# A change to a kernel

A Trainium2 kernel in raw Bass. Each change is traced through the code before it is run; then its result is given, and at the end why.

## The inputs

From the reference program:

~~~python
kernel_name = 'mk_conv_seq_d4_conv_nchw512_r2_53d69e'
~~~

The reference program's inputs, by name, type and shape:

~~~text
x: float32 [8, 256, 32, 32]
L0_conv_concepts: float32 [128, 32]
L0_conv_w_theta: float32 [32, 256]
L0_conv_w_phi: float32 [32, 256]
L0_conv_w_g: float32 [32, 256]
L0_conv_w_o: float32 [256, 32]
L0_conv_gamma_sa: float32 []
L0_conv_gamma_moca: float32 []
L1_conv_conv_w: float32 [10, 256]
L1_conv_conv_b: float32 [10]
L1_conv_lin1_w: float32 [40, 10]
L1_conv_lin2_w: float32 [10, 40]
L1_conv_gamma: float32 [1]
L2_conv_gn_scale: float32 [256]
L2_conv_gn_bias: float32 [256]
L2_conv_w_qkv: float32 [768, 256]
L2_conv_b_qkv: float32 [768]
L2_conv_w_proj: float32 [256, 256]
L2_conv_b_proj: float32 [256]
L3_conv_norm_w: float32 [256]
L3_conv_norm_b: float32 [256]
L3_conv_qkv_w: float32 [768, 256]
L3_conv_qkv_b: float32 [768]
L3_conv_proj_w: float32 [256, 256]
L3_conv_proj_b: float32 [256]
~~~

## The kernel

This version passes the check below. Parts that the changes do not touch are left out, as marked.

~~~python
from contextlib import ExitStack
import concourse.bass as bass
from concourse import mybir
B, C, N, P = 8, 256, 1024, 128
CT = C // P
HALF = 512
MT = N // P
D = 32
H = P // D
K = 10
STEPS = 2 * MT
EXPS = H * STEPS
SLOTS = 7
TILES_HALF = MT // 2
# ... lines 15 to 24 left out
P_COLS = CT * C
W3_COLS = CT * 3 * C
PAIRS = 8
TOK = 8
QUARTER = N // 4
UNITS = 8
POOL_HEADS = 7
FRONT_UNITS = ((0,), (1,), (2,), (3,), (4,), (5, 6), (7,), ())
class Tally:
    def __init__(self):
        self.k = 0
    def add(self, n=1):
        self.k += n
        return self.k
    def now(self):
        return self.k
class Ring:
    def __init__(self):
        self.free, self.step = list(range(SLOTS)), []
    def place(self):
        if self.step:
            return self.step.pop(0)
        self.free.append(self.free.pop(0))
        return self.free[-1]
    def skip(self, n):
        for _ in range(n):
# ... lines 51 to 58 stand in the diff
            if not self.free:
                self.free.append(held.pop(0))
            self.step.append(self.free.pop(0))
            return self.step[-1]
        for _ in range(H):
            held.append(take())
        for job in jobs:
            for n in range(places(job, single)):
                slot = take()
                held.insert(2 * n + 1 if job[0] == "max" else len(held), slot)
        self.free += held
def places(job, single):
    if job[0] == "v":
        return 2 if single else 1
    return {"max": 2, "late": 2, "stats": 0, "negate": 0, "apply": 0, "reread": 0, "concepts": 4, "softmax": 0, "turn": 4,
            "classes": 2, "norms": 2, "pool": 0, "regate": 0, "write": 4}.get(job[0], 1)
def wait(eng, sem, value):
    if value > 0:
        eng.wait_ge(sem, value)
QK_ORDER = ((1, 0), (0, 0), (1, 1), (0, 1))
def maxima(half):
    return [("max", half, n) for n in range(4 * TILES_HALF)]
# ... lines 81 to 83 left out
    for half in range(2):
# ... lines 85 to 119 left out
ENTRY = ([(1, ("apply",))] + list(zip((2, 3, 5, 7, 8, 10, 11, 12), (("front", _n) for _n in range(UNITS))))
         + [(MT + 1, ("stats", 0, 2)), (MT + 3, ("stats", 1, 2)), (MT + 5, ("gn", 0, 2)), (MT + 7, ("gn", 1, 2))])
def after_jobs():
    jobs = window_jobs(nxt=False, side=[(3, ("spread", -1))] + list(zip(AFTER_AT, AFTER)))
# ... lines 124 to 137 left out
def program(nc, x, w_l0, w_o, w_o_t, concepts, concepts_t, gammas, conv_w, conv_wt, conv_b, lin1_t, lin2_t,
# ... lines 139 to 144 left out
    with ctx:
        def sb(name, shape, dt=f32):
            return ctx.enter_context(nc.sbuf_tensor(name, shape, dt))
        def sem(name):
            return ctx.enter_context(nc.semaphore(name))
# ... lines 150 to 179 left out
        WP_ALL = WREG2[:, 0:P_COLS + CT]
        WP = WP_ALL[:, 0:P_COLS].rearrange("p (t c) -> p t c", t=CT)
        BP = WP_ALL[:, P_COLS:P_COLS + CT]
# ... lines 183 to 193 left out
        def exps(s, pair):
            return PR[:, (2 * s + pair) % 8, :]
# ... lines 196 to 226 left out
        WO = sb("WO", [P, H, C])
# ... lines 228 to 269 left out
        RING_SUM, RING_LAST = 6, 5
        FRONT = RB[:, 0, :]
        CP = [SUM[:, C * n:C * n + C].rearrange("p (r j g) -> p r j g", r=PAIRS, j=4) for n in range(2)]
# ... lines 273 to 277 left out
        SC = [WO[:, n, :].rearrange("p (r j g) -> p r j g", r=PAIRS, j=4) for n in range(2)]
# ... lines 279 to 287 left out
        ring_free = sem("ring_free")
# ... lines 289 to 296 left out
        half_kept = sem("half_kept")
# ... lines 298 to 305 left out
        x_out = sem("x_out")
        xin_in = sem("xin_in")
        xres_in = sem("xres_in")
        wqk_in = sem("wqk_in")
        wv_in = sem("wv_in")
        wp_in = sem("wp_in")
        gn_ready = sem("gn_ready")
        var_ready = sem("var_ready")
        pool_gn = sem("pool_gn")
        xn_ready = sem("xn_ready")
        y_ready = sem("y_ready")
        y_out = sem("y_out")
        w3_in = sem("w3_in")
        masks_in = sem("masks_in")
        masked = sem("masked")
        consts3 = sem("consts3")
        qk_full3 = sem("qk_full3")
        qk_kept3 = sem("qk_kept3")
        v_full3 = sem("v_full3")
        v_kept3 = sem("v_kept3")
        s_full3 = sem("s_full3")
        s_used3 = sem("s_used3")
        s_ready3 = sem("s_ready3")
        e_done3 = sem("e_done3")
        p_ready3 = sem("p_ready3")
        p_in3 = sem("p_in3")
        pv_pool3 = sem("pv_pool3")
        pv_dve3 = sem("pv_dve3")
        p_kept3 = sem("p_kept3")
        o_ready3 = sem("o_ready3")
        tr_done3 = sem("tr_done3")
        ot_done3 = sem("ot_done3")
        block = ctx.enter_context(nc.Block())
        def iteration(i, window):
            u = 2 * i + 2
            last = isinstance(i, int) and i == B - 1
            first = isinstance(i, int) and i == 0
            window(u, 0, window_jobs(post=not first, gn=True, ahead=int(first), trail=not first), i)
            window(u + 1, 1, window_jobs(nxt=not last, ahead=0 if last else 2, side=ENTRY if last else ()), i)
        TILES = MT * B
        P_DMAS = PAIRS
        def tokens(n):
            i = n % MT
            first = QUARTER * (i % 4) + P * (i // 4)
            return slice(first, first + P)
        def super_tile(ap, st):
            return ap.rearrange("p (j u) -> p j u", u=QUARTER)[:, :, P * st:P * st + P]
        def xn3(b):
            return X[:, 0] if b % 2 else XN
        def quarters(ap):
            return ap.rearrange("p (j u) -> p j u", u=P)
        @block.sync
        def _(sp):
# ... lines 359 to 398 left out
                else:
                    wait(sp, y_ready, i)
                    load(out_d[i - 1], XRES, y_out)
                wait(sp, y_out, 16 * i)
                load(XRES, out_d[i], xres_in)
            for i in range(B):
                sp_iteration(i)
            def load_xres(b):
                for t in range(CT):
                    load(XRES3[b % 2][t], out_d[b, :, t], xres_in)
            def next_xin(b):
                if b == 1:
                    sp.wait_ge(xn_ready, CT * (B + 1))
                else:
                    sp.wait_ge(v_full3, MT * (b - 1))
                load(xn3(b), out_d[b], xin_in)
            def share(b, st):
                S = 2 * b + st
                sp.wait_ge(p_ready3, S + 1)
                if b > 0:
                    sp.wait_ge(pv_pool3, MT * (b - 1) + 4 * st + 4)
                    sp.wait_ge(p_kept3, 2 * (b - 1) + st + 1)
                for pair in range(PAIRS):
                    load(PTK[2 * TOK * pair:2 * TOK * pair + 2 * TOK, st].rearrange("t h j g -> t (h j g)"),
                         SC[st][:, pair].rearrange("p j g -> p (j g)"), p_in3)
            def store(b):
                sp.wait_ge(y_ready, B + b + 1)
                for t in range(CT):
                    load(out_d[b, :, t], XRES3[b % 2][t], y_out)
            next_xin(1)
            for b in range(B):
# ... lines 430 to 439 stand in the diff
                if b < B - 2:
                    next_xin(b + 2)
                share(b, 0)
                if b > 1:
                    sp.wait_ge(y_out, 16 * (B + CT * (b - 1)))
                    load_xres(b)
                share(b, 1)
                if b > 0:
                    store(b - 1)
            store(B - 1)
            sp.wait_ge(y_out, 16 * (B + CT * B))
        @block.tensor
        def _(pe):
            ring = Ring()
            drained, exped, kept = Tally(), Tally(), Tally()
            held, flipped, kept_qk = {}, {}, {}
            pe_need = Tally()
            mm = nc.tensor.matmul
            def fill(reader, tally, back):
                slot = ring.place()
                if slot in held:
                    wait(pe, *held[slot])
                held[slot] = (reader, tally.now() - back)
                return RING[slot]
            def fill_until(reader, value):
                slot = ring.place()
                if slot in held:
                    wait(pe, *held[slot])
                held[slot] = (reader, value)
                return RING[slot]
            def bank():
                drained.add()
                return fill(ring_free, drained, 0)
            def all_read():
                wait(pe, ring_free, drained.now())
# ... lines 475 to 482 left out
            def qk_l0(g, which, half):
                placed_l0(g, which, half)
                kept_qk[g, which, half] = drained.now()
# ... lines 486 to 492 left out
            def max_scores(u, par, half, n):
                keys, t, pair = n // (2 * TILES_HALF), n // 2 % TILES_HALF, n % 2
                if n % (2 * TILES_HALF) == 0:
                    wait(pe, ring_free, max(kept_qk[u, 0, half], kept_qk[u, 1, keys]))
                first = HALF * half + P * t
                for h in (2 * pair, 2 * pair + 1):
# ... lines 499 to 501 left out
            def flip(u, half):
# ... lines 503 to 506 left out
                flipped[half] = drained.now()
            def scores(u, par, s):
                half, mt = s // MT, s % MT
                if mt == 0:
                    wait(pe, ring_free, max(kept_qk[u, 0, half], kept_qk[u, 1, 0], kept_qk[u, 1, 1]))
# ... lines 512 to 527 left out
                if mt == 0:
                    wait(pe, ring_free, flipped[half])
# ... lines 530 to 533 left out
            def values(u, par, s):
                half, mt = s // MT, s % MT
                if mt == 0:
                    wait(pe, half_kept, 2 * (2 * u + half) - 1)
# ... lines 538 to 545 left out
            def sums(n):
                kept.add(2)
                dst = fill(half_kept, kept, 0)
# ... lines 549 to 567 left out
            def qk_product(u, which, half, batch, unit):
# ... lines 569 to 576 left out
                kept_qk[u, which, half] = drained.now()
            def group_sums(k, batch):
                dst = bank()
                wait(pe, gn_ready, 2 * batch + k + 1)
                mm(dst[:, 0:CT], GROUP, MV[:, :, 0] if k == 0 else S2[:, :],
                   start=True, stop=True).then_inc(ring_full, 1)
            def output_product(o, half, batch):
                dst = bank()
                if o == 0:
                    pe.wait_ge(wp_in, 16)
                    wait(pe, norm_done, 2 * (2 * batch + 4) - 1 + half)
                for t in range(CT):
                    last = mm(dst, WP[:, t, P * o:P * o + P], OH[t][half],
                              start=(t == 0), stop=(t == CT - 1))
                last.then_inc(ring_full, 1)
# ... lines 592 to 594 left out
            def front_qk(b, unit):
                which, pair = unit // 4, unit % 4
# ... lines 597 to 606 left out
                for h in (2 * pair, 2 * pair + 1):
# ... lines 608 to 618 left out
            def first_values(n):
                dst = (AV[:, :], FRONT)[n % 2]
                if n == 0:
                    pe.wait_ge(consts3, 1)
                    pe.wait_ge(half_kept, 2 * (2 * (2 * B + 2)) - 1)
# ... lines 624 to 631 left out
            def window(u, par, jobs, i):
                for s in range(STEPS):
                    ring.begin(jobs[s], i is None)
# ... lines 635 to 637 left out
                    for job in jobs[s][:len(jobs[s]) - len(behind)] + [("values",)] + behind:
# ... lines 639 to 665 left out
                        elif job[0] == "gn":
                            group_sums(job[1], i + job[2])
                        elif job[0] == "post":
                            output_product(*job[1:], i - 1)
# ... lines 670 to 758 left out
            def prepare(jobs):
                for job in jobs:
                    if job[0] == "gn":
                        group_sums(job[1], 0)
# ... lines 763 to 784 left out
            ring.reset()
# ... lines 786 to 795 left out
            ring.reset()
            for i in range(B):
                iteration(i, window)
            def scores3(b, st):
                pe.wait_ge(qk_kept3, 2 * UNITS * (b + 1))
                wait(pe, s_used3, 2 * b + st)
                for j in range(4):
                    mm(S4[:, j, :], MA[:, :], MB[:, :], start=True, stop=False, skip_group_check=True)
                for g in range(2 * PAIRS):
                    cg, pair = g % 2, g // 2
                    for j in range(4):
                        first = P * st + 2 * TOK * pair + TOK * cg
                        row = slice(D * j, D * j + D)
                        last = mm(S4[64 * cg:64 * cg + 64, j, 64 * pair:64 * pair + 64],
                                  QD[b % 2][row, first:first + TOK, :].rearrange("p t h -> p (t h)"),
                                  KD[b % 2][row, :, first:first + TOK],
                                  start=False, stop=True, skip_group_check=True)
                last.then_inc(s_full3, 1)
            def transpose3(n):
                pe.wait_ge(o_ready3, n + 1)
                wait(pe, ot_done3, n)
                pe.wait_ge(v_kept3, min(TILES, n + MT + 5))
                for t in range(CT):
                    last = nc.tensor.transpose(AV[:, P * t:P * t + P],
                                               O3[n % 2][:, P * t:P * t + P], IDENT)
                last.then_inc(tr_done3, 1)
            def project3(b, st, o):
                pe.wait_ge(ot_done3, MT * b + 4 * st + 4)
                dst = bank()
                for t in range(CT):
                    last = mm(quarters(dst), WP3[:, t, P * o:P * o + P], super_tile(OT[:, t, :], st),
                              start=(t == 0), stop=(t == CT - 1))
                last.then_inc(ring_full, 1)
            for reader, value in held.values():
                wait(pe, reader, value)
# ... lines 831 to 840 stand in the diff
                    if b < B - 1:
                        for unit in FRONT_UNITS[k]:
# ... lines 843 to 862 stand in the diff
        def _(act):
            cs = Tally()
            ring = Ring()
            def keep_values(u, par, half):
                wait(act, av_done, STEPS * u + MT * (half + 1))
                wait(act, norm_done, 2 * u + half)
                nc.scalar.activation(OH[par][half], AV[:, :], ACT.Copy).then_inc(half_kept, 1)
            def keep_sums(n):
                wait(act, half_done, n + 1)
                wait(act, norm_done, n)
                nc.scalar.activation(RC[:, :], RING[ring.place()], ACT.Copy).then_inc(half_kept, 1)
                wait(act, half_kept, 2 * n + 2)
                act.dma_start(R16[:, :],
                              RC[0:P:D, :].rearrange("h (p c) -> h p c", p=D)).then_inc(sums_in, 16)
            def return_inverse(n):
                wait(act, inverted, n + 1)
                act.dma_start(RC[0:P:D, :].rearrange("h (p c) -> h p c", p=D),
                              R16[:, :]).then_inc(inverse_in, 16)
            def apply3(batch):
                wait(act, pool_gn, 4 * (batch + 1))
                src = XIN if batch == B else xn3(batch - B)
                for t in range(CT):
                    nc.scalar.activation(xn3(batch - B)[:, t], src[:, t], ACT.Identity, bias=GB[:, t:t + 1],
                                         scale=GA[:, t:t + 1]).then_inc(xn_ready, 1)
            def keep_qk(b, unit, bank):
                which, pair = unit // 4, unit % 4
                act.wait_ge(qk_full3, UNITS * b + unit + 1)
                for h in (2 * pair, 2 * pair + 1):
# ... lines 891 to 905 left out
            def window(u, par, jobs, i):
                early = par == 1 and i is None
                for s in range(STEPS):
                    ring.begin(jobs[s], i is None)
# ... lines 910 to 913 left out
                    for h in range(H):
                        pair, one = h // 2, h % 2
                        wait(act, st_full, EXPS * u + H * s + h + 1)
                        if one == 0:
                            prior = s - 4
                            wait(act, av_done, STEPS * u + prior + 1)
                            if prior % MT in POOL_TILES:
                                wait(act, pool_used, 2 * POOL_SUMS * (2 * u + prior // MT)
                                     + 2 * max(POOL_TILES.index(prior % MT) - 1, 0) + pair + 1)
                            else:
                                wait(act, half_done, 2 * u + prior // MT + 1)
                        nc.scalar.activation(exps(s, pair)[:, HALF * one:HALF * one + HALF],
                                             RING[ring.place()], ACT.Exp,
                                             scale=1.0 if i is None else float(D) ** -0.5
                                             ).then_inc(exp_done, 1)
                    for job in jobs[s]:
                        if job[0] == "sums":
                            keep_sums(2 * u - 1 + s // MT)
                        elif job[0] == "front":
                            keep_qk(0, job[1], RING[ring.place()])
                        elif job[0] == "apply":
                            apply3(B)
                        else:
                            ring.skip(places(job, i is None))
# ... lines 938 to 947 left out
                    nc.scalar.activation(E[g], E[g], ACT.Exp).then_inc(act_done, 1)
                elif stage[0] == "norms":
                    act.wait_ge(cs_ready, cs.add())
                    nc.scalar.activation(NRM[g], NRM[g], ACT.Sqrt).then_inc(act_done, 1)
                elif stage[0] == "gates":
                    act.wait_ge(cs_ready, cs.add())
                    nc.scalar.activation(ZE[:, :], ZE[:, :], ACT.Sigmoid).then_inc(act_done, 1)
            act.wait_ge(cs_ready, cs.add())
            nc.scalar.activation(RWS[:, :], RW[:, :], ACT.Sqrt).then_inc(act_done, 1)
            window(0, 0, window_jobs(trail=False, single=True), None)
            window(1, 1, after_jobs(), None)
            keep_values(1, 1, 1)
            keep_sums(3)
            return_inverse(3)
            for stage in AFTER:
                after(1, stage)
            ring.reset()
            for i in range(B):
                iteration(i, window)
            def exp3(b, st):
                act.wait_ge(s_ready3, 2 * b + st + 1)
                nc.scalar.activation(CP[st], CP[st], ACT.Exp,
                                     scale=float(D) ** -0.5).then_inc(e_done3, 1)
            def keep_p(b, st):
                act.wait_ge(p_in3, 16 * P_DMAS * (2 * b + st + 1))
                wait(act, pv_dve3, MT * b + 4 * st)
                nc.scalar.activation(CPV[st], PTK[:, st, POOL_HEADS:NHEAD], ACT.Copy).then_inc(p_kept3, 1)
            def keep_o(n):
                act.wait_ge(tr_done3, n + 1)
                nc.scalar.activation(OT[:, :, tokens(n)],
                                     AV[:, 0:C].rearrange("p (t q) -> p t q", t=CT),
                                     ACT.Copy).then_inc(ot_done3, 1)
            ring.only(RING_LAST)
            keep_values(2 * B + 1, 1, 1)
            keep_first(0, AV[:, :])
# ... lines 983 to 997 stand in the diff
                    if b < B - 1:
                        for unit in FRONT_UNITS[k]:
                            keep_qk(b + 1, unit, FRONT)
                    if 0 <= n < TILES:
                        keep_o(n)
                    if b < B - 1:
                        keep_v(b + 1, k)
                    if b < B - 2 and k == (6 if b else 7):
                        apply3(B + b + 2)
        @block.gpsimd
        def _(pool):
            gn = Tally()
            def norm_factors(batch, scale, bias):
                wait(pool, var_ready, batch + 1)
                def link(ins):
                    ins.then_inc(pool_gn, 1)
                    wait(pool, pool_gn, gn.add())
                link(nc.gpsimd.tensor_tensor(RSTD[:, :], VE[:, :], MHALF[:, :], ALU.pow))
                link(nc.gpsimd.tensor_tensor(GA[:, :], RSTD[:, :], scale, ALU.mult))
                link(nc.gpsimd.tensor_tensor(GT[:, :], MG[:, :], GA[:, :], ALU.mult))
                link(nc.gpsimd.tensor_tensor(GB[:, :], bias, GT[:, :], ALU.subtract))
            def norm_apply(batch):
                pool.wait_ge(wqk_in, 16)
                norm_factors(batch, GNS, GNB)
                for t in range(CT):
                    nc.gpsimd.tensor_scalar(XN[:, t], XIN[:, t], GA[:, t:t + 1], GB[:, t:t + 1],
                                            ALU.mult, ALU.add).then_inc(xn_ready, 1)
            def window(u, par, jobs, i):
                for s in range(STEPS):
                    half, mt = s // MT, s % MT
                    if mt in POOL_TILES[1:]:
                        rank = POOL_TILES.index(mt)
                        for pair in range(2):
                            wait(pool, exp_done, EXPS * u + H * s + 2 * pair + 2)
                            if rank == 1:
                                wait(pool, half_done, 2 * u + half)
                                so_far = exps(s - 1, pair)
                            else:
                                wait(pool, pool_used, 2 * POOL_SUMS * (2 * u + half) + 2 * (rank - 2)
                                           + pair + 1)
                                so_far = ACC[:, pair, :]
                            nc.gpsimd.tensor_tensor(ACC[:, pair, :], so_far, exps(s, pair),
                                                    ALU.add).then_inc(pool_used, 1)
                    if jobs and ("gn", 1, 1) in jobs[s]:
                        if i < B - 1:
                            norm_apply(i + 1)
                        else:
                            pool.wait_ge(w3_in, 16 * 2)
                            norm_factors(B, GNS3, GNB3)
            nc.gpsimd.memset(MHALF[:, :], -0.5)
            window(0, 0, None, None)
            window(1, 1, None, None)
            norm_apply(0)
            for i in range(B):
                iteration(i, window)
            def products(n):
                b, i = n // MT, n % MT
                st, j = i // 4, i % 4
                pool.wait_ge(p_in3, 16 * P_DMAS * (2 * b + st + 1))
                pool.wait_ge(v_kept3, n + 1)
                wait(pool, o_ready3, n - 1)
                heads = slice(0, POOL_HEADS)
                grid = [P, POOL_HEADS, D, NHEAD]
                nc.gpsimd.tensor_tensor(
                    PV[n % 2].rearrange("p (h d g) -> p h d g", h=NHEAD, d=D)[:, heads],
                    PTK[:, st, heads, j, :].unsqueeze(2).broadcast_to(grid),
                    VC[b % 2][i].rearrange("p (g d) -> p d g", d=D).unsqueeze(1).broadcast_to(grid),
                    ALU.mult).then_inc(pv_pool3, 1)
            norm_factors(B + 1, GNS3, GNB3)
            pool.wait_ge(av_done, STEPS * (2 * B + 2))
            for b in range(B + 1):
                for k in range(MT):
                    n = MT * b + k - 3
                    if b < B - 2 and k == (6 if b else 7):
                        norm_factors(B + b + 2, GNS3, GNB3)
                    if 0 <= n < TILES:
                        products(n)
        @block.vector
        def _(dve):
            ring = Ring()
            drained = Tally()
            steps = Tally()
            acts = Tally()
            def link(ins):
                ins.then_inc(dve_step, 1)
                dve.wait_ge(dve_step, steps.add())
            def bank():
                wait(dve, ring_full, drained.add())
                return RING[ring.place()]
            def own():
                dve.wait_ge(ring_free, drained.now())
            def split_qk(bias, which, half, par):
# ... lines 1090 to 1092 left out
                nc.vector.scalar_tensor_tensor(out=LO[par][:, which, cols], in0=src, scalar=bias,
                                               in1=HI[par][:, which, cols].bitcast(f32), op0=ALU.add,
                                               op1=ALU.subtract).then_inc(ring_free, 1)
            def keep_v(u, par, part, bias):
                src, n = bank(), 4
                wait(dve, av_done, STEPS * (u - 1))
                nc.vector.tensor_tensor(VT[par][:, n * part:n * part + n, :],
                                        src[:, 0:P * n].rearrange("p (m c) -> p m c", c=P),
                                        bias.unsqueeze(1).broadcast_to([P, n, P]),
                                        ALU.add).then_inc(ring_free, 1)
                own()
                dve.sem_inc(v_ready, 1)
            def keep_v_l0(u, part):
                nc.vector.tensor_copy(ENC[:, :], bank()).then_inc(ring_free, 1)
                keep_v(u, u, part, ZB[:, :])
            def row_max(half, n):
                keys, t, pair = n // (2 * TILES_HALF), n // 2 % TILES_HALF, n % 2
                for h in (2 * pair, 2 * pair + 1):
                    nc.vector.tensor_reduce(out=MX[:, h, t, keys:keys + 1], in_=bank(), op=ALU.max,
                                            axis=AX.X).then_inc(ring_free, 1)
# ... lines 1113 to 1116 left out
            def flip(half):
                src = bank()
                grid = [P, TILES_HALF, P]
                nc.vector.tensor_tensor(NMR[:, half, :].rearrange("p (t q) -> p t q", q=P),
                                        src[:, 0:P].unsqueeze(1).broadcast_to(grid),
                                        PICK.unsqueeze(2).broadcast_to(grid), ALU.mult).then_inc(ring_free, 1)
            def invert(n):
                wait(dve, half_kept, 2 * (n + 1))
                wait(dve, sums_in, 16 * (n + 1))
                nc.vector.reciprocal(R16[:, :], R16[:, :]).then_inc(inverted, 1)
            def normalise(par, half):
                nc.vector.tensor_tensor(OH[par][half], OH[par][half], bank(), ALU.mult).then_inc(ring_free, 1)
# ... lines 1129 to 1142 left out
            def group_stats(k, batch):
                src = bank()
                if k == 0:
                    mean, dev, square = src[:, 0:CT], src[:, CT:2 * CT], src[:, 2 * CT:3 * CT]
                    nc.vector.tensor_copy(MG[:, :], mean)
                    nc.vector.tensor_tensor(DEV[:, :], mean, MV[:, :, 0], ALU.subtract)
                    link(nc.vector.tensor_tensor(dev, mean, MV[:, :, 0], ALU.subtract))
                    link(nc.vector.tensor_tensor(square, dev, DEV[:, :], ALU.mult))
                    nc.vector.tensor_tensor(S2[:, :], square, MV[:, :, 1], ALU.add).then_inc(ring_free, 1)
                    own()
                    dve.sem_inc(gn_ready, 1)
                else:
                    nc.vector.tensor_scalar(VE[:, :], src[:, 0:CT], EPS, None, ALU.add).then_inc(ring_free, 1)
                    own()
                    dve.sem_inc(var_ready, 1)
            def residual(o, half, batch, bias):
                src = bank()
                cols = slice(HALF * half, HALF * half + HALF)
                if o == 0 and half == 0:
                    wait(dve, xres_in, 16 * (batch + 1))
                nc.vector.scalar_tensor_tensor(out=XRES[:, o, cols], in0=src, scalar=bias[:, o:o + 1],
                                               in1=XRES[:, o, cols], op0=ALU.add,
                                               op1=ALU.add).then_inc(ring_free, 1)
                if o == CT - 1 and half == 1:
                    own()
                    dve.sem_inc(y_ready, 1)
            def window(u, par, jobs, i):
                early = par == 1 and i is None
                for s in range(STEPS):
                    ring.begin(jobs[s], i is None)
                    ring.skip(H)
                    for job in jobs[s]:
                        if job[0] == "spread":
                            normalise(1 - par if job[1] else par, 1 if job[1] else 0)
                        elif job[0] in ("sums", "front", "apply"):
                            ring.skip(places(job, False))
# ... lines 1179 to 1193 left out
                        elif job[0] == "gn":
                            group_stats(job[1], i + job[2])
                        elif job[0] == "post":
                            residual(*job[1:], i - 1, BP)
                        else:
                            after(0, job)
                    if s == (2 if early else INVERT_AT) and ("sums",) in jobs[SUM_AT]:
                        invert(2 * u - 1)
                    if s == MT + INVERT_AT:
                        invert(2 * u)
# ... lines 1204 to 1206 left out
            def after(g, stage):
# ... lines 1208 to 1218 left out
                elif what == "encode":
                    nc.vector.tensor_copy(ENC[:, :], bank()).then_inc(ring_free, 1)
                elif what == "concepts":
                    for n in range(4):
                        src = bank().rearrange("p (j q) -> p j q", q=P)
                        link(nc.vector.tensor_reduce(out=CM4[:, n, :], in_=src, op=ALU.max, axis=AX.X))
                        nc.vector.tensor_tensor(E[g][:, H * n:H * n + H, :], src,
                                                CM4[:, n, :].unsqueeze(2).broadcast_to([P, H, P]),
                                                ALU.subtract).then_inc(ring_free, 1)
# ... lines 1228 to 1236 left out
                elif what == "turn":
                    for n in range(4):
                        nc.vector.tensor_copy(PT[g][:, :, P * n:P * n + P],
                                              bank().rearrange("p (j q) -> p j q", q=P)).then_inc(ring_free, 1)
                elif what == "mix":
                    nc.vector.tensor_scalar(LATC[g][:, HALF * half:HALF * half + HALF], bank(), GAM[:, 1:2], None,
                                            ALU.mult).then_inc(ring_free, 1)
                elif what == "classes":
                    for part in range(2):
# ... lines 1246 to 1248 left out
                        nc.vector.scalar_tensor_tensor(out=SQ[g][:, cols], in0=src, scalar=CB[:, :],
                                                       in1=OM[g][:, cols], op0=ALU.add,
                                                       op1=ALU.mult).then_inc(ring_free, 1)
                    own()
                    dve.sem_inc(pe_ready, 1)
                elif what == "norms":
                    for part in range(2):
                        nc.vector.tensor_copy(NRM[g][:, HALF * part:HALF * part + HALF],
                                              bank()).then_inc(ring_free, 1)
# ... lines 1258 to 1267 left out
                elif what == "hidden":
                    nc.vector.tensor_scalar(HID[:, :], bank()[0:4 * K, 0:H], 0.0, None,
                                            ALU.max).then_inc(ring_free, 1)
                elif what == "gates":
                    nc.vector.tensor_copy(ZE[:, :], bank()[:, 0:1]).then_inc(ring_free, 1)
# ... lines 1273 to 1279 left out
                elif what == "write":
                    t, part = stage[1] // 2, stage[1] % 2
                    for j in range(H):
                        xs = X[:, H * g + j, t, HALF * part:HALF * part + HALF]
                        nc.vector.tensor_tensor(xs, bank(), xs, ALU.add).then_inc(ring_free, 1)
# ... lines 1285 to 1287 left out
            def keep_weights():
                src = bank()
                nc.vector.tensor_scalar(GG[:, 0, :], src[:, 0:D], GAM[:, 0:1], None, ALU.mult)
                nc.vector.tensor_copy(GG[:, 1, :], src[:, D:2 * D]).then_inc(ring_free, 1)
            def prepare(jobs):
                for job in jobs:
                    if job[0] == "stats":
                        statistics(0)
                    elif job[0] == "gn":
                        group_stats(job[1], 0)
# ... lines 1298 to 1347 left out
            ring.reset()
            window(0, 0, window_jobs(trail=False, single=True), None)
            window(1, 1, after_jobs(), None)
            ring.skip(1)
            for stage in WRITES[:-1]:
                after(0, stage)
            invert(3)
# ... lines 1355 to 1360 left out
            ring.reset()
# ... lines 1362 to 1374 left out
                    nc.vector.memset(LB[TWO, 0:P].bitcast(f32), 1.0)
                    link(nc.vector.tensor_copy(LB[TWO, P:P + C], B3))
                    link(nc.vector.scalar_tensor_tensor(out=B3N, in0=LB[TWO, P:P + C].bitcast(f32),
                                                        scalar=IDENT[TWO, 3 * D + 1:3 * D + 2],
                                                        in1=B3N, op0=ALU.mult, op1=ALU.add))
                    link(nc.vector.tensor_scalar(LB[TWO, P:P + C], B3N, -1.0, None, ALU.mult))
                    dve.sem_inc(consts3, 1)
            def step(ins):
                ins.then_inc(dve_step, 1)
                return steps.add()
            def centre(b, st):
                S, rows = 2 * b + st, CP[st].rearrange("p r j g -> p (r j) g")
                dve.wait_ge(s_full3, S + 1)
                scored = nc.vector.tensor_reduce(
                    out=CP[st].rearrange("p r j g -> p j r g"),
                    in_=S4[:, :, :].rearrange("p j (r g t) -> p j r g t", r=PAIRS, g=NHEAD),
                    op=ALU.max, axis=AX.X)
                scored.then_inc(s_used3, 1)
                dve.wait_ge(s_used3, S + 1)
                link(nc.vector.tensor_reduce(out=M3[:, :], in_=rows, op=ALU.max, axis=AX.X))
                nc.vector.tensor_tensor(rows, rows, M3[:, :].unsqueeze(2).broadcast_to([P, 4 * PAIRS, NHEAD]),
                                        ALU.subtract).then_inc(s_ready3, 1)
            def weigh(b, st):
                S, rows = 2 * b + st, CP[st].rearrange("p r j g -> p (r j) g")
                dve.wait_ge(e_done3, S + 1)
                wait(dve, p_in3, 16 * P_DMAS * (S - 1))
                link(nc.vector.tensor_reduce(out=R3[:, 0, :], in_=rows, op=ALU.add, axis=AX.X))
                link(nc.vector.reciprocal(R3[:, 1, :], R3[:, 0, :]))
                nc.vector.tensor_tensor(SC[st].rearrange("p r j g -> p (r j) g"), rows,
                                        R3[:, 1, :].unsqueeze(2).broadcast_to([P, 4 * PAIRS, NHEAD]),
                                        ALU.mult).then_inc(p_ready3, 1)
            def products(n):
                b, i = n // MT, n % MT
                st, j = i // 4, i % 4
                dve.wait_ge(p_kept3, 2 * b + st + 1)
                dve.wait_ge(v_kept3, n + 1)
                wait(dve, o_ready3, n - 1)
                heads = slice(POOL_HEADS, NHEAD)
                grid = [P, NHEAD - POOL_HEADS, D, NHEAD]
                nc.vector.tensor_tensor(
                    PV[n % 2].rearrange("p (h d g) -> p h d g", h=NHEAD, d=D)[:, heads],
                    CPV[st][:, :, j, :].unsqueeze(2).broadcast_to(grid),
                    VC[b % 2][i].rearrange("p (g d) -> p d g", d=D).unsqueeze(1).broadcast_to(grid),
                    ALU.mult).then_inc(pv_dve3, 1)
            def outputs(n):
                dve.wait_ge(pv_dve3, n + 1)
                dve.wait_ge(pv_pool3, n + 1)
                wait(dve, tr_done3, n - 1)
                nc.vector.tensor_reduce(out=O3[n % 2], in_=PV[n % 2].rearrange("p (c g) -> p c g", g=NHEAD),
                                        op=ALU.add, axis=AX.X).then_inc(o_ready3, 1)
            def residual3(b, st, o):
                src = bank()
                if st == 0 and o == 0:
                    dve.wait_ge(xres_in, 16 * (B + CT * max(b + 1, 2)))
                cols = super_tile(XRES3[b % 2][o], st)
                nc.vector.scalar_tensor_tensor(out=cols, in0=quarters(src), scalar=BP3[:, o:o + 1], in1=cols,
                                               op0=ALU.add, op1=ALU.add).then_inc(ring_free, 1)
                if st == 1 and o == CT - 1:
                    own()
                    dve.sem_inc(y_ready, 1)
# ... lines 1435 to 1441 stand in the diff
                for k in range(MT):
# ... lines 1443 to 1467 stand in the diff
    from concourse.bass_utils import run_bass_kernel_spmd
    a = {k: np.asarray(v) for k, v in inputs.items()}
    def column(v):
        return v.reshape(CT, P).T
    def rows(w):
        return w.T.reshape(CT, P, C).transpose(1, 0, 2)
    def heads(v):
        return np.tile(v.reshape(NHEAD, D).T, (4, 1))
    def packs(wq, wk, wv, wp, bq, bk, bv, bp, scale, bias):
        qk = np.stack([rows(wq).reshape(P, CT, 2, P), rows(wk).reshape(P, CT, 2, P)], axis=3)
        bqk = np.stack([column(bq), column(bk)], axis=2)
        return (np.concatenate([qk.reshape(P, -1), bqk.reshape(P, -1), column(scale), column(bias)], axis=1),
                np.concatenate([rows(wv).reshape(P, -1), np.broadcast_to(bv[None], (P, C))], axis=1),
                np.concatenate([rows(wp).reshape(P, -1), column(bp)], axis=1))
    w2 = a["L2_conv_w_qkv"].reshape(C // D, 3, D, C)
    b2 = a["L2_conv_b_qkv"].reshape(C // D, 3, D)
    p2 = packs(*(w2[:, n].reshape(C, C) for n in range(3)), a["L2_conv_w_proj"],
               *(b2[:, n].reshape(C) for n in range(3)), a["L2_conv_b_proj"],
               a["L2_conv_gn_scale"], a["L2_conv_gn_bias"])
    eye = np.eye(P)
    block = np.kron(np.eye(H), np.ones((D, D)))
# ... lines 1489 to 1529 left out
~~~

## The check

Each version is built for the chip and then run in the instruction-level simulator with its race detector on. The run must end, and the outputs must be finite and agree with the reference within bounds. A version can fail by a data race, a semaphore race, a deadlock, NaN or inf, wrong values, a read of memory that it has not written, or a refusal by the build. The simulator fills memory that was never written with NaN and refuses most reads of bytes that still belong to an earlier tile.

## Change 1, to the kernel above

~~~diff
--- before.py
+++ after.py
@@ -51,8 +51,8 @@
             self.place()
     def reset(self):
         self.free = list(range(SLOTS))
-    def only(self, slot):
-        self.free = [slot]
+    def only(self, *slots):
+        self.free = list(slots)
     def begin(self, jobs, single):
         held = []
         def take():
@@ -430,10 +430,10 @@
                 if b == 0:
                     share(0, 0)
                     next_xin(2)
+                    share(0, 1)
                     sp.wait_ge(y_ready, B)
                     load_xres(1)
                     load(out_d[B - 1], XRES, y_out)
-                    share(0, 1)
                     sp.wait_ge(y_out, 16 * B)
                     load_xres(0)
                     continue
@@ -831,10 +831,12 @@
             pe.wait_ge(masked, 1)
             scores3(0, 0)
             for n in range(MT // 2):
+                if n == 3:
+                    scores3(0, 1)
                 first_values(n)
             ring.only(RING_LAST)
             sums(2 * (2 * B + 1) + 1)
-            pe.wait_ge(half_kept, 2 * (2 * (2 * B + 2)))
+            posted = 0
             for b in range(B + 1):
                 for k in range(MT):
                     n = MT * b + k - 5
@@ -843,20 +845,25 @@
                             front_qk(b + 1, unit)
                     if b == 0 and k == 2:
                         spread(2 * (2 * B + 1) + 1)
-                    if b == 0 and k == 4:
-                        for half in range(2):
-                            for o in range(CT):
-                                output_product(o, half, B - 1)
                     if 0 <= n < TILES:
                         transpose3(n)
                     if b > 0 and k in (1, 2, 5, 6):
                         project3(b - 1, k // 4, 0 if k in (1, 5) else 1)
                     if b < B - 2 and k in ((3, 4) if b else (5, 6)):
                         group_sums(k - (3 if b else 5), B + b + 2)
-                    if b < B and k == 3:
+                    if b == 0 and k == 5:
+                        ring.only(0, 1, 2, 3)
+                        wait(pe, s_used3, 2)
+                        for half in range(2):
+                            for o in range(CT):
+                                output_product(o, half, B - 1)
+                        posted = drained.now()
+                        ring.only(RING_LAST)
+                    if 0 < b < B and k == 3:
                         scores3(b, 1)
                     if b < B - 1:
                         if k == 7:
+                            wait(pe, ring_free, posted)
                             scores3(b + 1, 0)
                         front_v(b + 1, k)
         @block.scalar
@@ -983,15 +990,16 @@
             exp3(0, 0)
             keep_first(1, FRONT)
             keep_first(2, AV[:, :])
+            apply3(B + 1)
             keep_first(3, FRONT)
+            exp3(0, 1)
             keep_sums(2 * (2 * B + 1) + 1)
-            apply3(B + 1)
+            keep_p(0, 0)
             return_inverse(2 * (2 * B + 1) + 1)
-            keep_p(0, 0)
             for b in range(B + 1):
                 for k in range(MT):
                     n = MT * b + k - 5
-                    if b < B and k in (1, 5) and (b, k) != (0, 1):
+                    if 0 < b < B and k in (1, 5):
                         exp3(b, k // 4)
                     if b < B and k in (3, 7) and (b, k) != (0, 3):
                         keep_p(b, k // 4)
@@ -1435,7 +1443,8 @@
             ring.only(RING_LAST)
             centre(0, 0)
             weigh(0, 0)
-            invert(2 * (2 * B + 1) + 1)
+            centre(0, 1)
+            weigh(0, 1)
             dve.wait_ge(av_done, STEPS * (2 * B + 2))
             dve.wait_ge(pool_used, 2 * POOL_SUMS * 2 * (2 * B + 2))
             for b in range(B + 1):
@@ -1443,25 +1452,31 @@
                     n = MT * b + k - 4
                     if b > 0 and k in (2, 3, 6, 7):
                         residual3(b - 1, k // 4, 0 if k in (2, 6) else 1)
-                    if b == 0 and k in (4, 5):
-                        for o in range(CT):
-                            residual(o, k - 4, B - 1, BP)
                     if 0 < b < B - 2 and k in (4, 5):
                         group_stats(k - 4, B + b + 2)
-                    if b < B and k in (1, 5) and (b, k) != (0, 1):
+                    if 0 < b < B and k in (1, 5):
                         weigh(b, k // 4)
                     if 0 <= n < TILES:
                         outputs(n)
                     if 0 <= n + 1 < TILES:
                         products(n + 1)
-                    if b < B and k in (0, 4) and (b, k) != (0, 0):
+                    if 0 < b < B and k in (0, 4):
                         centre(b, k // 4)
                     if b < B - 2 and k == (2 if b else 4):
                         statistics(B + b + 2)
                     if b == 0 and k == 3:
+                        invert(2 * (2 * B + 1) + 1)
+                    if b == 0 and k == 4:
                         normalise(1, 1)
+                    if b == 0 and k == 5:
+                        group_stats(0, B + 2)
+                        ring.only(0, 1, 2, 3)
                     if b == 0 and k in (5, 6):
-                        group_stats(k - 5, B + 2)
+                        for o in range(CT):
+                            residual(o, k - 5, B - 1, BP)
+                    if b == 0 and k == 6:
+                        ring.only(RING_LAST)
+                        group_stats(1, B + 2)
 def kernel(**inputs):
     import numpy as np
     import concourse.bacc as bacc
~~~

### Trace

1. Hunks in order.
   - `Ring.only` takes several slots.
   - SP issues `share(0, 1)` before waiting `y_ready`.
   - PE runs `scores3(0, 1)` before `first_values(3)`. It loses `pe.wait_ge(half_kept, 2 * (2 * (2 * B + 2)))`. `output_product` moves from k=4 to k=5 on slots 0..3, and a `posted` wait precedes `scores3(b + 1, 0)`.
   - ACT moves `apply3(B+1)` ahead of `keep_first(3)`. `exp3(0,1)` and `keep_p(0,0)` move up.
   - DVE runs `centre/weigh(0,1)` in the prologue, `invert` at k=3, and the residuals at k=5,6 on slots 0..3.

2. Do the ring sequences agree? PE in b=0: spread (slot 5) at k=2, `group_sums(0)` (slot 5) at k=5, then products (half,o) = 00, 01, 10, 11. With `free=[0,1,2,3]`, `place` returns 0, 1, 2, 3. Then comes `group_sums(1)` on slot 5 at k=6. DVE: normalise at k=4, `group_stats(0)`, residual 00, 01 at k=5 on slots 0, 1, residual 10, 11 at k=6 on slots 2, 3, then `only(RING_LAST)` and `group_stats(1)`. Slots and `ring_full` counts pair one to one.

3. Could the late `invert` close a cycle? ACT stops at `return_inverse` until DVE reaches the end of b=0, k=3. Before that DVE issues `products(0)`, which needs `p_kept3 >= 1` and `v_kept3 >= 1`. `keep_p(0, 0)` now stands before `return_inverse`. It needs `p_in3 >= 128`, given by `share(0,0)` after `weigh(0,0)`. `invert` needs `half_kept` and `sums_in`, both from the earlier `keep_sums`. PE may sit in `spread` at k=2, but nothing needed by `invert` comes after it. No cycle.

4. The prologue scores. `scores3(0,1)` waits `s_used3 >= 1`, from the first reduce of `centre(0,0)`, so S4 has been read before it is overwritten. `centre(0,1)` waits `s_full3 >= 2`. `exp3(0,1)` waits `s_ready3 >= 2`, and `weigh(0,1)` waits `e_done3 >= 2`. ACT reaches `exp3(0,1)` after `keep_first(3)`, whose matmuls follow `scores3(0,1)` on PE. The counts are met. 30 unnumbered

5. S4 against slots 0..3: `wait(pe, s_used3, 2)` precedes the products, and `posted` is taken after four `bank()` calls. DVE reaches that `ring_free` total with residual 11 at k=6. PE at k=7 needs `o_ready3 >= 3` for `transpose3(2)`, given by `outputs(2)` at DVE k=6. The `posted` wait is then met. `keep_p(0,1)` at ACT k=7 needs `pv_dve3 >= 4`, from `products(3)` at DVE k=6. DVE k=7 `products(4)` then gets `p_kept3 >= 2`. This runs through.

6. SP: `share(0,1)` waits `p_ready3 >= 2`, which no longer depends on the loop. `next_xin(2)` waits `v_full3 >= 8`. `y_ready >= B` comes from DVE k=6. `residual3(0,...)` at b=1 waits for `xres_in`. The order is sound.

7. Does DVE now write PV before PE's `sums` has read its exponentials? Formerly `invert` waited on `half_kept` before any product. Now `products(0)` waits `p_kept3 >= 1`. On ACT `keep_p(0,0)` follows `keep_sums`, which itself did `wait(act, half_done, n + 1)`. That chain replaces the old one for DVE.

8. What did the removed PE wait on `half_kept` guard? Slot 5 has its own guard: `sums` sets `held[5]`, and `spread`'s fill waits on it. But FRONT and AV are not in the ring after this point. `first_values(3)` writes `(AV, FRONT)[3 % 2]` = FRONT, read by ACT in `keep_first(3, FRONT)`. The old wait was met only after `keep_sums`, which follows `keep_first(3)` on ACT's FIFO, so FRONT was drained before `front_qk(1, 0)` at b=0, k=0.

9. Is there another guard for FRONT? `front_qk(1, 0)` needs the normalised batch 1, signalled by `xn_ready` from `apply3(B + 1)`. Before, that call also stood after `keep_first(3)` and would have carried the order. Now it stands before `keep_first(3)`, so `xn_ready` says nothing about the FRONT read. `qk_kept3 >= 16` was already reached before `scores3(0,0)`. PE can thus finish `first_values(3)` and `sums` and reach `front_qk(1,0)` while ACT still copies FRONT. A wait on `v_kept3` inside `front_qk` would order them. Its lines 597 to 606 are left out, so this is not proved. The Trainium skill's PSUM page says a TensorE write and a ScalarE read in one bank and quadrant collide.

10. AV: `first_values(2)` wrote AV and `keep_first(2)` read it before `apply3(B+1)` on ACT. If `front_v(1,0)` follows an `xn_ready` wait, AV is drained by that chain. FRONT is the exposed bank.

11. `output_product` moved behind `transpose3(0)`. Formerly k=4 products preceded `tr_done3` 1. Now `transpose3(0)` at k=5 increments `tr_done3`, so ACT may run `keep_o(0)` into OT while products read OH. OT holds CT × N = 2048 elements per partition, the same as four OH halves of 512. Whether they share bytes is in lines left out. If they do, this is a second unordered write.

12. Early `centre(0,1)` uses SUM columns 256..511, `weigh(0,1)` uses WO[:,1], and `share(0,1)` uses PTK[:,1]. Their st=0 counterparts were already written this early, but the st=1 bytes formerly came after the `av_done` and `pool_used` waits. The prior uses of those bytes are in omitted lines, and no printed reader conflicts.

13. Weighing: semaphore counts, slots and deadlock paths all close. The open place is FRONT between `keep_first(3, FRONT)` and `front_qk(1,0)`. Both printed orderings that carried it were removed together. OT against OH is second. The forecast is a data race, with real doubt because the waits of `front_qk` are unseen.

Verdict before the run: it fails with a data race (chance of passing: 46 in 100).

### Result

The version failed with a semaphore race.

~~~text
SemaphoreRace: SP (I-167) increments semaphore 152:p_in3 from 128 to 144 and is not ordered after Pool (I-20876)'s wait for it >= 128, which can be met by SP (I-156) (incremented it to 16), SP (I-157) (incremented it to 32), SP (I-158) (incremented it to 48), SP (I-159) (incremented it to 64), SP (I-160) (incremented it to 80), SP (I-161) (incremented it to 96), SP (I-162) (incremented it to 112), SP (I-163) (incremented it to 128) and also by SP (I-157) (incremented it to 32), SP (I-158) (incremented it to 48), SP (I-159) (incremented it to 64), SP (I-160) (incremented it to 80), SP (I-161) (incremented it to 96), SP (I-162) (incremented it to 112), SP (I-163) (incremented it to 128) and this update: on hardware the wait may pass after either.
~~~

## Trying a fix

No step found this. SP I-156 to I-163 are the eight loads of `share(0, 0)`, taking `p_in3` to 128. I-167, the first of `share(0, 1)`, makes it 144, and can stand in for I-156 in Pool I-20876's wait for 128, likely in `products(0)`. `share(0, 1)` waits only for `p_ready3 >= 2`. The change fed that from the prologue `weigh(0, 1)`. Before, it came at k=5, after DVE had waited for `p_kept3` and `pv_pool3`. ACT's `keep_p(0, 0)` is exposed too. SP must see the earlier share landed: a wait in `share` for 128 times S covers every reader and share. Separately, steps 8 and 9 left `FRONT` unguarded; PE needs `v_kept3 >= MT` before `front_qk(1, 0)`.

~~~diff
--- before.py
+++ after.py
@@ -416,4 +416,5 @@
                 S = 2 * b + st
                 sp.wait_ge(p_ready3, S + 1)
+                wait(sp, p_in3, 16 * P_DMAS * S)
                 if b > 0:
                     sp.wait_ge(pv_pool3, MT * (b - 1) + 4 * st + 4)
@@ -837,4 +838,5 @@
             ring.only(RING_LAST)
             sums(2 * (2 * B + 1) + 1)
+            pe.wait_ge(v_kept3, MT)
             posted = 0
             for b in range(B + 1):
~~~

SP's new wait orders I-167 after all eight increments that Pool counted, and needs only loads already issued, so it cannot deadlock. `v_kept3` should reach 8 with `keep_first(3)`, as the thresholds of `products` and `transpose3` imply, and ACT gets there without the PE loop. The risk is a hidden data race: `OT` against `OH` with the later `output_product`, or early writes to the st=1 bytes of `SUM`, `WO` or `PTK`, whose layouts are unseen. Chance of passing: 66 in 100.

The patched version failed with a data race.

~~~text
PsumBankConflict: PSUM bank conflict (core 0): Activation WRITE(SUM) and the earlier DVE READ(SUM) both use PSUM bank 7, partitions 0-31, and nothing orders them: the earlier instruction is DVE instruction #1799 and engine Activation is only synchronized with DVE instructions through #1796. Two engines may not access one 2048-byte PSUM bank within the same 32-partition quadrant at the same time, reads included and whether or not their bytes overlap (here partitions 0-127 on DVE and 0-127 on Activation): the bank is one single-ported RAM per partition and the hardware does not arbitrate. On trn2 the NEFF runs to completion and NRT reports TRAINIUM_NC_ERROR_TYPE_PSUM_COLLISION (NRT_EXEC_COMPLETED_WITH_ERR, code 1004), a colliding read can return corrupted data and a colliding Activation or DVE write is mostly dropped; measured for every pairing of a PE write, an Activation read or write and a DVE read or write in one block, clean across quadrants and across banks. Order the two with a semaphore wait, or put them on different banks. (neuron-cc's scheduler fences such pairs, in a pass co
~~~

### A second try, on top of the first

The first fault is gone; another now shows. The message, cut at its end, names a DVE read of `SUM`, #1799, and an ACT write to that bank, synchronized only through #1796. After the subtract of `centre(0, 1)`, which releases `exp3(0, 1)`, `weigh(0, 1)` runs a reduce, a reciprocal and the multiply reading `CP[1]`: three later, so likely #1796 and #1799. After `keep_sums`, ACT's next write is `keep_p(0, 0)`, into `CPV[0]`, whose placement is left out and likely lies in `SUM`. The change put `exp3(0, 1)` and `weigh(0, 1)` before it; formerly `products(0)` had waited for `p_kept3` first. Its `p_in3` wait covers only `weigh(0, 0)`. ACT must wait for `p_ready3 >= 2`; loop calls keep their printed order.

~~~diff
--- before.py
+++ after.py
@@ -997,4 +997,5 @@
             exp3(0, 1)
             keep_sums(2 * (2 * B + 1) + 1)
+            act.wait_ge(p_ready3, 2)
             keep_p(0, 0)
             return_inverse(2 * (2 * B + 1) + 1)
~~~

`p_ready3` reaches 2 on the multiply that reads `CP[1]`, so ACT's write follows the last DVE read of the bank. `weigh(0, 1)` needs only `exp3(0, 1)`, already past on ACT, so no cycle forms, and DVE next touches the bank after `p_kept3`. What remains is a fault further on: `OT` against `OH`, the earlier `PTK` store, or the products on slots 0 to 3, partly resting on unseen layouts. Chance of passing: 66 in 100.

The patched version passed the check.

The run confirms that both reported faults are gone; the patched version was not run on a chip. Both waits that answer a message are cures. `keep_p(0, 0)` and the later `return_inverse` now wait for `weigh(0, 1)`, and each share for the one before. `CPV` in `SUM` was a guess. "left `FRONT` unguarded" overstates step 9's "this is not proved": the `v_kept3` wait rests on unseen lines.

## Why change 1 failed

An engine's first wait for a total on a semaphore that DMAs share is safe from a further DMA's increment only if that increment is ordered after the wait, or after all the increments that the wait counted. The message applies this rule. The Trainium skill's DMA page backs it: with two DMAs in flight on one semaphore, later completions can fill the count. A chip could read `PTK` bytes that have not landed (not run).

Before the change, SP also stood behind `sp.wait_ge(y_ready, B)`, and DVE reached that total only after `outputs(0)` with its `dve.wait_ge(pv_pool3, n + 1)`.

The second fault has another rule: ACT and DVE may not use one PSUM bank and quadrant at once, even at different columns. The Trainium skill's PSUM page names this collision. Before, DVE issued `weigh(0, 1)` at k=5, behind the `p_kept3` wait of `products(0)` at k=3, which kept it after ACT's write.

The trace in hindsight. Step 6 went wrong. It noted that `share(0,1)` waits `p_ready3 >= 2`, "which no longer depends on the loop", and closed with "The order is sound". It asked only whether each wait could be met, never which increments could meet it. Step 3 likewise took `p_in3 >= 128` as given by `share(0,0)` alone; its finding that no cycle forms holds. Step 13's claim that the semaphore counts close fails for the same reason.

The second fault was missed in steps 4 and 12. Step 4 checked that `exp3(0,1)` and `weigh(0,1)` get their counts, and step 12 looked at bytes by half. Neither asked what ACT does next, while DVE still reads the bank in `weigh(0, 1)`. The placement of `CPV` is left out, so the trace could raise this only as an open question.

Steps 9 to 11 put the race on FRONT and, second, on OT against OH. No message names either. The `v_kept3` wait came in with the first patch. OT against OH was left as it was, and the check reports no race there in the patched version.

To carry over. When a change issues a DMA batch earlier on a semaphore it shares with the previous batch, find what orders its first increment after every engine's wait for the previous total, or after all the increments of that total. Reaching the count does not show which DMAs made it. When work moves to another place on one engine, also check each PSUM bank it reads or writes against every access, read or write, that another engine makes to the same bank and quadrant and that no wait orders.
